# A change to a kernel

A Trainium2 kernel in raw Bass. Each change is traced through the code before it is run; then its result is given, and at the end why.

## The inputs

The reference program's inputs, by name, type and shape:

~~~text
x: float32 [32, 112, 256]
ctx_1024: float32 [32, 375, 256]
mask_BxS2_bf1: bool [32, 375]
L0_attn_wq: float32 [256, 1024]
L0_attn_wk: float32 [256, 1024]
L0_attn_wv: float32 [256, 1024]
L0_attn_wo: float32 [1024, 256]
L0_attn_proj: float32 [64, 64]
L0_attn_w1: float32 [256, 1024]
L0_attn_b1: float32 [1024]
L0_attn_w2: float32 [1024, 256]
L0_attn_b2: float32 [256]
L0_attn_g1: float32 [256]
L0_attn_beta1: float32 [256]
L0_attn_g2: float32 [256]
L0_attn_beta2: float32 [256]
L0_xattn_norm_w: float32 [256]
L0_xattn_norm_b: float32 [256]
L0_xattn_ctx_norm_w: float32 [256]
L0_xattn_ctx_norm_b: float32 [256]
L0_xattn_Wq: float32 [256, 1024]
L0_xattn_Wkv: float32 [256, 2048]
L0_xattn_Wo: float32 [1024, 256]
L0_ffn_Wr: float32 [256, 8]
L0_ffn_br: float32 [8]
L0_ffn_W1: float32 [8, 256, 1024]
L0_ffn_b1: float32 [8, 1024]
L0_ffn_W2: float32 [8, 1024, 256]
L0_ffn_b2: float32 [8, 256]
~~~

## The kernel

This version passes the check below. Parts that the changes do not touch are left out, as marked.

~~~python
from contextlib import ExitStack
import concourse.bass as bass
from concourse import mybir
F32 = mybir.dt.float32
F16 = mybir.dt.float16
BF16 = mybir.dt.bfloat16
U8 = mybir.dt.uint8
ALU = mybir.AluOpType
ACT = mybir.ActivationFunctionType
AXX = mybir.AxisListType.X
P = 128
B, T, D = 32, 112, 256
S2 = 375
H, DH = 16, 64
INNER = H * DH
FF = 1024
KD = D // P
KI = INNER // P
E = 8
# ... lines 20 to 24 left out
GT = G4 * T
JT, JP = 3, S2 // 3
WSCALE = 64.0
UNSCALE = 1.0 / WSCALE
EPS = 1e-5
MASKED = 3.0e38
WCOLS = KD * INNER
def at_least(eng, sem, n):
    if isinstance(n, int) and n <= 0:
        return
    eng.wait_ge(sem, n)
def settle(eng, passed, *waits):
    for sem, n in waits:
        at_least(eng, sem, n)
    eng.sem_inc(passed, 1)
def split_product(pe, out, lhs, rhs, first, last):
    (lh, ll), (rh, rl) = lhs, rhs
    pe.matmul(out, lh, rh, start=first, stop=False)
    pe.matmul(out, lh, rl, start=False, stop=False)
    return pe.matmul(out, ll, rh, start=False, stop=last)
def decoder_kernel(nc, a, out):
    root = ExitStack()
    with root:
        def sem(name):
            return root.enter_context(nc.semaphore(name))
        def sb_in(stack):
            return lambda name, shape, dt: stack.enter_context(nc.sbuf_tensor(name, shape, dt))
        def psum_in(stack):
            return lambda name, shape, dt=F32: stack.enter_context(nc.psum_tensor(name, shape, dt))
        sb = sb_in(root)
        x_sb = sb("x_sb", [T, B, D], F32)
        ident = sb("ident", [P, P], F32)
        half_neg = sb("half_neg", [P, 4], F32)
        consts_done = sem("consts_done")
        passed = sem("passed")
# ... lines 60 to 62 left out
def layer1(nc, a, x_sb, ident, half_neg, consts_done, passed, sb_in, psum_in, sem):
    stack = ExitStack()
    with stack:
        sb, psum = sb_in(stack), psum_in(stack)
        names = ["wq", "wk", "wv", "wo", "w1", "w2"]
        hi = {n: sb(f"a_{n}_hi", [P, WCOLS], F16) for n in names}
        lo = {n: sb(f"a_{n}_lo", [P, WCOLS], F16) for n in names}
# ... lines 70 to 74 left out
        def pair(name, k, c0, n, width):
            c = k * width + c0
            return hi[name][:, c:c + n], lo[name][:, c:c + n]
# ... lines 78 to 82 left out
        h_hi, h_lo = (sb(f"h_{n}", [P, 2, KD, GT], F16) for n in ("hi", "lo"))
# ... lines 84 to 91 left out
        o_hi, o_lo = (sb(f"o_{n}", [P, 2, KI, T], F16) for n in ("hi", "lo"))
# ... lines 93 to 95 left out
        ff_hi, ff_lo = (sb(f"ff_{n}", [P, FT, GT], F16) for n in ("hi", "lo"))
# ... lines 97 to 99 left out
        NPB = 4
        pb = [psum(f"a_pb{i}", [P, 512]) for i in range(NPB)]
        s_ps = [psum(f"a_s{i}", [P, 512]) for i in range(2)]
        o_ps = [psum(f"a_o{i}", [P, 512]) for i in range(2)]
        def several(kind, n):
            return [(kind, i) for i in range(n)]
        PRE = several("T1", KD) + several("Q", KI) + several("K", KI) + several("V", 2 * G4)
        UNITS = G4 * H // 4
        STEPS = UNITS + 8
        VALUES_AT, TURN_AT = 2, 4
        W_AT = 9
# ... lines 111 to 124 left out
        MAIN = (attention_uses(False) + several("Q", KI)[EARLY:] + several("T2", KD) + several("K", KI)
                + several("F", FT) + several("V", 2 * G4) + several("Y", G4))
        LAST = attention_uses(True) + several("T2", KD) + several("F", FT) + several("Y", G4)
        PER = len(MAIN)
# ... lines 129 to 135 left out
        def ready(u):
            return PER * u[0] + u[1] + 1
        def freed(u):
            return PER // NPB * u[0] + u[1] // NPB + 1
        def bank(u):
            return pb[u[1] % NPB]
        def free_of(u):
            return pb_free[u[1] % NPB]
        def is_first(g):
            return isinstance(g, int) and g == 0
        def is_last(g):
            return isinstance(g, int) and g == NG - 1
# ... lines 148 to 152 left out
        pb_ready = sem("a_pb_ready")
        pb_free = [sem(f"a_pb_free{i}") for i in range(NPB)]
# ... lines 155 to 159 left out
        s_ready, s_masked, av_done, rec_done, o_done, o_hi_done = (
            sem(f"a_{n}") for n in ("s_ready", "s_masked", "av_done", "rec_done", "o_done", "o_hi_done"))
# ... lines 162 to 166 left out
            def claim(u):
                at_least(pe, free_of(u), freed(u) - 1)
                return bank(u)
# ... lines 170 to 210 left out
            def values(g, u):
                b, quad = divmod(u, 4)
                pe.wait_ge(s_masked, UNITS * g + u + 1)
                at_least(pe, o_done, UNITS * g + u - 1)
                for i in range(4):
                    mm = pe.matmul(o_ps[u % 2][0:T, i * (DH + 1):(i + 1) * (DH + 1)], sm[0:T + 1, u % NSM, i * T:(i + 1) * T],
                                   v1[0:T + 1, b, 4 * quad + i, :], start=True, stop=True)
                mm.then_inc(av_done, 1)
# ... lines 219 to 346 left out
        def _(dve):
            def ln_stats(ln, b, rows):
                return dve.bn_stats(stats[:, ln, b, :], rows(b))
            def ln_moments(g, ln):
                settle(dve, passed, (stats_done[ln], G4 * (g + 1)))
                for b in range(G4):
                    ins = dve.bn_aggr(mom[:, ln, b, :], stats[:, ln, b, :])
                ins.then_inc(mom_done[ln], 1)
            def ln_rows(g, ln, b, rows, dst):
                if b == 0:
                    dve.wait_ge(rstd_done[ln], g + 1)
                ins = dve.tensor_scalar(dst(b), rows(b), mom[:, ln, b, 0:1], rstd[:, ln, b:b + 1], ALU.subtract, ALU.mult)
# ... lines 359 to 365 left out
            def phi(g, kind, i):
# ... lines 367 to 369 left out
                if kind == "Q":
                    for r in range(2):
                        rows = slice(DH * r, DH * (r + 1))
                        ins = dve.scalar_tensor_tensor(qz[rows, 2 * i + r, :], ps[rows, 0:GT], 0.0, phi_exp[rows, i % 2, :],
                                                       ALU.max, ALU.add)
                else:
                    ins = dve.scalar_tensor_tensor(kt[:, i, :], ps[:, 0:GT], 0.0, phi_exp[:, i % 2, :], ALU.max, ALU.add)
# ... lines 377 to 393 left out
            def out_low(g, j):
                b, half = divmod(j, 2)
                u = use(g, "O", j)
                dve.wait_ge(o_hi_done, UNITS // 2 * g + j + 1)
                dve.tensor_tensor(o_lo[:, b % 2, 4 * half:4 * half + 4, :], bank(u)[:, 0:4 * T].rearrange("p (m t) -> p m t", t=T),
                                  o_hi[:, b % 2, 4 * half:4 * half + 4, :], ALU.subtract).then_inc(free_of(u), 1)
# ... lines 400 to 486 left out
        def _(pool):
            def ln_rstd(g, ln):
                settle(pool, passed, (mom_done[ln], g + 1))
                pool.tensor_scalar(rstd[:, ln, :], mom[:, ln, :, 1], EPS, None, ALU.add).then_inc(eps_done[ln], 1)
                pool.wait_ge(eps_done[ln], g + 1)
                pool.tensor_tensor(rstd[:, ln, :], rstd[:, ln, :], half_neg[0:T, :], ALU.pow).then_inc(rstd_done[ln], 1)
            def body(g):
# ... lines 494 to 500 left out
                pool.tensor_tensor(xsum[:, :, :], x1[:, :, :], x_sb[:, bass.ds(G4 * g, G4), :], ALU.add).then_inc(xs1_done, 1)
                pool.wait_ge(xs1_done, g + 1)
                pool.tensor_tensor(xsum[:, :, :], xsum[:, :, :], b2[:, :].unsqueeze(1).to_broadcast([T, G4, D]),
                                   ALU.add).then_inc(xs_done, 1)
# ... lines 505 to 511 left out
def load_layer1(nc, a, x_sb, ident, half_neg, consts_done, causal, hi, lo, vectors, sb_in, psum_in, sem):
    stack = ExitStack()
    with stack:
        sb, psum = sb_in(stack), psum_in(stack)
# ... lines 516 to 551 left out
        def _(pool):
            pool.memset(proj2[:, :], 0.0).then_inc(p2_zero, 1)
            pool.memset(ident[:, :], 1.0).then_inc(consts_done, 1)
# ... lines 555 to 585 left out
        def _(act):
            for n in range(NT):
                act.wait_ge(turn_ready, n + 1)
                act.activation(turned[:, n, :, :], turn_ps[n % 4][:, :].rearrange("p (i c) -> p i c", c=P),
                               ACT.Identity).then_inc(turn_done, 1)
            for n in range(NT):
                act.wait_ge(fold_ready, n + 1)
                act.activation(folded(hi, n), fold_bank(n), ACT.Identity).then_inc(fold_hi, 1)
            for i, (_, h, _) in enumerate(jobs):
                act.wait_ge(loaded[i % NST], 16 * (i // NST + 1))
                act.activation(h, stage[i % NST][:, :], ACT.Identity, scale=WSCALE).then_inc(hi_done, 1)
        @block.vector
        def _(dve):
            for n in range(NT):
                dve.wait_ge(fold_hi, n + 1)
                dve.tensor_tensor(folded(lo, n), fold_bank(n), folded(hi, n), ALU.subtract).then_inc(fold_lo, 1)
            for i, (_, h, l) in enumerate(jobs):
                dve.wait_ge(hi_done, i + 1)
                dve.scalar_tensor_tensor(l, stage[i % NST][:, :], WSCALE, h, ALU.mult, ALU.subtract).then_inc(lo_done, 1)
def layer2(nc, a, x_sb, ident, half_neg, passed, sb_in, psum_in, sem):
    stack = ExitStack()
    with stack:
        sb, psum = sb_in(stack), psum_in(stack)
        names = ["q", "k", "v", "o"]
        hi = {n: sb(f"b_w{n}_hi", [P, WCOLS], F16) for n in names}
        lo = {n: sb(f"b_w{n}_lo", [P, WCOLS], F16) for n in names}
        gx, bx, gc, bc = (sb(f"b_{n}", [P, KD], F32) for n in ("gx", "bx", "gc", "bc"))
        load_layer2(nc, a, hi, lo, (gx, bx, gc, bc), sb_in, sem)
        def pair(name, k, c0, n, width):
            c = k * width + c0
            return hi[name][:, c:c + n], lo[name][:, c:c + n]
# ... lines 617 to 626 left out
        xn = sb("xn", [T, D], F32)
        cn32 = sb("cn32", [P, KD, S2], F32)
        cn_hi, cn_lo = (sb(f"cn_{n}", [P, 2, KD, SP2], F16) for n in ("hi", "lo"))
        xt32 = sb("xt32", [P, KD, T], F32)
        xt_hi, xt_lo = (sb(f"xt_{n}", [P, 2, KD, T], F16) for n in ("hi", "lo"))
        k2 = sb("k2", [P, 2, H, SP2], F16)
        v2_hi, v2_lo = (sb(f"v2_{n}", [JP, 2, JT, INNER], F16) for n in ("hi", "lo"))
        q2_hi = sb("q2_hi", [P, 2, H, T], F16)
        qz_lo = sb("qz_lo", [P, 2, H, T], F16)
        s_neg = sb("s_neg", [T, 2, S2], F32)
        neg_max = sb("neg_max", [T, 4], F32)
        p32 = sb("p32", [T, 4, S2], F32)
# ... lines 639 to 679 stand in the diff
        zeroed, stats_zeroed = sem("b_zeroed"), sem("b_stats_zeroed")
        pb_ready = sem("b_pb_ready")
        pb_free = [sem(f"b_pb_free{i}") for i in range(NPB)]
# ... lines 683 to 697 stand in the diff
            body(0, 0)
            body(1, 1)
            with eng.Fori(1, B // 2 - 1) as i:
                for par in range(2):
# ... lines 702 to 711 stand in the diff
            def load(n, par):
                settle(sp, passed, (xc_done, n - 1))
                sp.dma_start(ctx[:, par, :, :], a["ctx_1024"][bass.ds(n, 1), :, :].rearrange(
                    "a (p t) d -> p (a t) d", t=JT)).then_inc(ctx_loaded[par], 16)
                settle(sp, passed, (mask_done, n - 1))
# ... lines 717 to 720 left out
            with sp.Fori(1, B // 2) as i:
                for par in range(2):
                    load(2 * i + par, par)
        @block.tensor
        def _(pe):
# ... lines 726 to 741 stand in the diff
            def piece(n, par, s):
                kind, j = PIECES[s]
                if s == PIECES.index(("q", 0)):
                    pe.wait_ge(xt_done, n + 1)
                if s == 0:
                    pe.wait_ge(cn_done, KD * (n + 1))
                ps = claim(use_piece(n, s))
                if kind == "q":
                    for i in range(4):
                        for k in range(KD):
                            mm = split_product(pe, ps[:, i * T:(i + 1) * T], pair("q", k, (4 * j + i) * P, P, INNER),
# ... lines 753 to 757 left out
                else:
                    t, half = divmod(j, 2)
                    cols = slice(t * JP, (t + 1) * JP)
                    for k in range(KD):
                        mm = split_product(pe, ps[0:JP, :], (cn_hi[:, par, k, cols], cn_lo[:, par, k, cols]),
                                           pair("v", k, half * 512, 512, INNER), k == 0, k == KD - 1)
                mm.then_inc(pb_ready, 1)
            def written(n, kind, j):
                use = use_piece(n, PIECES.index((kind, j)))
                pe.wait_ge(pb_free[use[1] % NPB], freed(use))
            def scores(b, par, h):
                written(b, "q", h // 8)
                written(b, "k", h // 2)
                at_least(pe, s_masked, H * b + h - 1)
                ps, keys = s_ps[h % 2][0:T, 0:S2], k2[:, par, h, 0:S2]
                pe.matmul(ps, q2_hi[:, par, h, :], keys, start=True, stop=False)
# ... lines 774 to 782 stand in the diff
                    for j in range(2 * JT):
                        written(b, "v", j)
                pe.wait_ge(pt_lo_done, H * b + h + 1)
                if h % 8 == 0:
                    at_least(pe, o_lo_done, 2 * b + h // 8)
                r, c = DH * (h % 2), (h // 2 % 4) * T
# ... lines 789 to 805 stand in the diff
                    if not is_last(b):
                        piece(b + 1, 1 - par, s)
                    if s + AHEAD < H:
# ... lines 809 to 827 stand in the diff
                piece(0, 0, s)
# ... lines 829 to 851 stand in the diff
                act.wait_ge(pb_ready, ready(use))
                ps = bank(use)
                if kind == "q":
                    for r in range(2):
                        for rows in half_rows:
                            ins = act.activation(q2_hi[rows, par, 8 * j + r:8 * j + 8:2, :],
                                                 ps[half_rows[r], 0:4 * T].rearrange("p (m t) -> p m t", t=T), ACT.Identity,
                                                 scale=UNSCALE * DH ** -0.5)
                elif kind == "k":
                    for r, rows in enumerate(half_rows):
                        ins = act.activation(k2[rows, par, 2 * j + r, 0:S2], ps[rows, 0:S2], ACT.Identity, scale=UNSCALE)
                else:
                    t, half = divmod(j, 2)
                    ins = act.activation(v2_hi[:, par, t, half * 512:(half + 1) * 512], ps[0:JP, :], ACT.Identity, scale=UNSCALE)
                ins.then_inc(piece_hi, 1)
            def softmax_exp(b, h):
                act.wait_ge(s_masked, H * b + h + 1)
                at_least(act, p_norm_done, H * b + h - 3)
                act.activation(p32[:, h % 4, :], s_neg[:, h % 2, :], ACT.Exp, bias=neg_max[:, h % 4:h % 4 + 1], scale=-1.0,
# ... lines 871 to 904 stand in the diff
                piece_high(0, 0, s)
# ... lines 906 to 911 stand in the diff
            def prep_stats(n, par, tiles):
                dve.wait_ge(ctx_loaded[par], 16 * (half_of(n) + 1))
                at_least(dve, mom_done, n)
                for t in tiles:
                    src = ctx[:, par, t, :] if t < JT else x_row(n)
                    ins = dve.bn_stats(stats[0:JP if t < JT else T, t, :], src)
                if JT in tiles:
                    ins.then_inc(stats_done, 1)
            def prep_moments(n):
                settle(dve, passed, (stats_done, n + 1), (shift_neg, n), (xn_done, n))
                for t in range(NT4):
                    ins = dve.bn_aggr(mom[0:JP if t < JT else T, t, :], stats[0:JP if t < JT else T, t, :])
# ... lines 924 to 930 stand in the diff
                use = use_piece(n, s)
                kind, j = PIECES[s]
                dve.wait_ge(piece_hi, NCH * n + s + 1)
                ps = bank(use)
                if kind == "q":
                    for r, rows in enumerate(half_rows):
                        heads = slice(8 * j + r, 8 * j + 8, 2)
                        ins = dve.scalar_tensor_tensor(qz_lo[rows, par, heads, :], ps[rows, 0:4 * T].rearrange("p (m t) -> p m t", t=T),
                                                       UNSCALE * DH ** -0.5, q2_hi[rows, par, heads, :], ALU.mult, ALU.subtract)
                elif kind == "k":
                    for r, rows in enumerate(half_rows):
                        h = 2 * j + r
                        ins = dve.scalar_tensor_tensor(k2[half_rows[1 - r], par, h, 0:S2], ps[rows, 0:S2], UNSCALE,
                                                       k2[rows, par, h, 0:S2], ALU.mult, ALU.subtract)
                else:
                    t, half = divmod(j, 2)
                    cols = slice(half * 512, (half + 1) * 512)
                    ins = dve.scalar_tensor_tensor(v2_lo[:, par, t, cols], ps[0:JP, :], UNSCALE, v2_hi[:, par, t, cols],
                                                   ALU.mult, ALU.subtract)
                ins.then_inc(pb_free[use[1] % NPB], 1)
            def mask_max(b, par, h):
                waits = [(s_ready, H * b + h + 1), (p_exp, H * b + h - 1)]
                if h == 0:
                    waits.append((mask_done, b + 1))
                settle(dve, passed, *waits)
                dve.tensor_tensor_reduce(s_neg[:, h % 2, :], s_ps[h % 2][0:T, 0:S2], mask_bias[:, par, :], -1.0, 3.4e38,
                                         ALU.add, ALU.min, neg_max[:, h % 4:h % 4 + 1]).then_inc(s_masked, 1)
            def sum_reciprocal(b, h):
                dve.wait_ge(p_exp, H * b + h + 1)
# ... lines 960 to 976 stand in the diff
                dve.bn_aggr(z_mom[:, :], z_stats[:, :]).then_inc(z_mom_done, 1)
            def norm_out(b):
                dve.wait_ge(z_rstd_done, b + 1)
# ... lines 980 to 1008 stand in the diff
                            prep_stats(b + 2, par, (STATS_AT.index(s),))
                        if s == 6:
                            prep_moments(b + 2)
                        if s == 8:
                            prep_x(b + 2)
            def half_of(n):
                return n // 2 if isinstance(n, int) else halves[0]
# ... lines 1016 to 1022 left out
            for s in range(NCH):
                piece_low(0, 0, s)
# ... lines 1025 to 1028 left out
            body(0, 0)
            body(1, 1)
            with dve.Fori(1, B // 2 - 1) as i:
                halves[0] = i + 1
                for par in range(2):
# ... lines 1034 to 1039 stand in the diff
            norm_out(B - 1)
        @block.gpsimd
        def _(pool):
            def mask(n, par):
                settle(pool, passed, (mask_loaded[par], 16 * (half_of(n) + 1)),
                       (s_masked, H * (n - 1)))
                pool.tensor_scalar(mask_bias[:, par, :].rearrange("q (t p) -> q t p", t=JT),
                                   mask8[:, par, :].rearrange("q (p t) -> q t p", t=JT), -1.0, MASKED, ALU.add,
                                   ALU.mult).then_inc(mask_done, 1)
            def prep_rstd(n):
                settle(pool, passed, (mom_done, n + 1), (xc_done, n), (xn_done, n))
                pool.tensor_scalar(rstd[:, :], mom[:, :, 1], EPS, None, ALU.add).then_inc(eps_done, 1)
                pool.wait_ge(eps_done, n + 1)
                pool.tensor_tensor(rstd[:, :], rstd[:, :], half_neg[:, :], ALU.pow).then_inc(rstd_done, 1)
                pool.wait_ge(rstd_done, n + 1)
                pool.tensor_tensor(shift[:, :], mom[:, :, 0], rstd[:, :], ALU.mult).then_inc(shift_neg, 1)
                settle(pool, passed, (shift_neg, n + 1))
                pool.tensor_scalar(shift[:, :], shift[:, :], -1.0, None, ALU.mult).then_inc(shift_done, 1)
# ... lines 1058 to 1076 stand in the diff
                pool.tensor_tensor(cn_lo[:, par, k, 0:S2], cn32[:, k, :], cn_hi[:, par, k, 0:S2], ALU.subtract).then_inc(cn_done, 1)
            def residual_rstd(b):
                settle(pool, passed, (z_mom_done, b + 1))
                pool.tensor_scalar(z_rstd[:, :], z_mom[:, 1:2], EPS, None, ALU.add).then_inc(z_eps, 1)
                pool.wait_ge(z_eps, b + 1)
                pool.tensor_tensor(z_rstd[:, :], z_rstd[:, :], half_neg[0:T, 0:1], ALU.pow).then_inc(z_rstd_done, 1)
            def normalise(b, h):
                settle(pool, passed, (p_sum_rec, H * b + h + 1), (t_ready, H * b + h - 3))
                pool.tensor_scalar(p_norm[:, h % 4, :], p32[:, h % 4, :], p_rec[:, h % 4:h % 4 + 1], 0.0, ALU.mult,
                                   ALU.add).then_inc(p_norm_done, 1)
            def body(b, par):
                for s in range(H):
                    if s + 2 < H:
                        normalise(b, s + 2)
                    elif not is_last(b):
# ... lines 1092 to 1098 stand in the diff
                            prep_rstd(b + 2)
                        if s == 7:
# ... lines 1101 to 1108 stand in the diff
            pool.memset(mom[:, :, :], 1.0).then_inc(stats_zeroed, 1)
            pool.memset(qz_lo[:, :, :, :], 0.0).then_inc(zeroed, 1)
            mask(0, 0)
            for n in range(2):
                prep_rstd(n)
                prep_rows(n, n)
                split_x(n, n)
                for k in range(KD):
                    split_ctx(n, n, k)
# ... lines 1118 to 1129 left out
def load_layer2(nc, a, hi, lo, vectors, sb_in, sem):
    stack = ExitStack()
    with stack:
        sb = sb_in(stack)
# ... lines 1134 to 1152 left out
        def _(act):
            for i, (_, n) in enumerate(jobs):
                act.wait_ge(loaded[i % NST], 16 * (i // NST + 1))
                act.activation(hi[n][:, :], stage[i % NST][:, :], ACT.Identity, scale=WSCALE).then_inc(hi_done, 1)
# ... lines 1157 to 1162 left out
def layer3(nc, a, out, x_sb, ident, half_neg, passed, sb_in, psum_in, sem):
    stack = ExitStack()
    with stack:
        sb = sb_in(stack)
# ... lines 1167 to 1172 left out
        FAR = 1024.0
# ... lines 1174 to 1180 left out
        with mid:
# ... lines 1182 to 1189 left out
            route(nc, a, x_sb, ident, passed, wr, br, b1, b2, rev, slot_id, earlier, FAR, probs, place, load_expert, sb_in, psum_in, sem)
            dispatch(nc, x_sb, slot_id, place, gather, buf_hi, buf_lo, sb_in, psum_in, sem)
            experts(nc, passed, w1_raw, w2_raw, w1_loaded, w2_loaded, load_expert, b1, b2, buf_hi, buf_lo, y_t, sb_in, psum_in, sem)
        combine(nc, out, x_sb, ident, half_neg, passed, probs, gather, y_t, sb_in, psum_in, sem)
def route(nc, a, x_sb, ident, passed, wr, br, b1, b2, rev, slot_id, earlier, FAR, probs, place, load_expert, sb_in, psum_in, sem):
    stack = ExitStack()
    with stack:
        sb, psum = sb_in(stack), psum_in(stack)
# ... lines 1198 to 1205 left out
        vec_loaded, const_done, xs_done, turn_ready, xt_done, logit_ready, logit_done = (
            sem(f"r_{n}") for n in ("vec_loaded", "const_done", "xs_done", "turn_ready", "xt_done", "logit_ready", "logit_done"))
# ... lines 1208 to 1215 left out
        def is_first(g):
            return isinstance(g, int) and g == 0
# ... lines 1218 to 1230 left out
        def _(pool):
            for e in range(E):
                ins = pool.memset(rev[:, e:e + 1], float(E - e))
            ins.then_inc(const_done, 1)
            for c in range(CAP):
                ins = pool.memset(slot_id[:, c:c + 1], c - FAR)
            ins.then_inc(const_done, 1)
# ... lines 1238 to 1242 left out
        def _(pe):
            pe.wait_ge(vec_loaded, 16 * (2 + 2 * E))
            def logits_of(g, par):
                pe.wait_ge(xt_done, g + 1)
# ... lines 1247 to 1268 left out
        def _(act):
            def body(g, par):
                act.wait_ge(turn_ready, g + 1)
                at_least(act, logit_ready, g - 1)
                for k in range(KD):
                    ins = act.activation(xt[:, par, k, :], turn_ps[2 * par + k][:, 0:GT], ACT.Identity)
# ... lines 1275 to 1305 left out
            then(dve.tensor_reduce(top["sum"][:, :], w["exp"], AXX, ALU.add))
# ... lines 1307 to 1324 left out
def dispatch(nc, x_sb, slot_id, place, gather, buf_hi, buf_lo, sb_in, psum_in, sem):
    stack = ExitStack()
    with stack:
        sb, psum = sb_in(stack), psum_in(stack)
        x_hi, x_lo = (sb(f"d_x_{n}", [T, 2, G4, D], F16) for n in ("hi", "lo"))
# ... lines 1330 to 1340 left out
        def is_first(g):
            return isinstance(g, int) and g == 0
# ... lines 1343 to 1398 left out
def experts(nc, passed, w1_raw, w2_raw, w1_loaded, w2_loaded, load_expert, b1, b2, buf_hi, buf_lo, y_t, sb_in, psum_in, sem):
    stack = ExitStack()
    with stack:
        sb, psum = sb_in(stack), psum_in(stack)
        FT, HALF = FF // P, ES // 2
        w1_hi, w1_lo, w2_hi, w2_lo = (sb(f"e_{n}", [P, 2, WCOLS], F16) for n in ("w1_hi", "w1_lo", "w2_hi", "w2_lo"))
        h_hi, h_lo = (sb(f"e_h_{n}", [P, FT, ES], F16) for n in ("hi", "lo"))
        NR = 4
        r32 = sb("r32", [P, NR, ES], F32)
        NPB = 4
        pb = [psum(f"e_pb{i}", [P, 2, 512]) for i in range(NPB)]
        USES = FT + KD
        pb_ready = sem("e_pb_ready")
        pb_free = [sem(f"e_pb_free{i}") for i in range(NPB)]
# ... lines 1413 to 1423 left out
        def is_last(i, par):
            return isinstance(i, int) and i == E // 2 - 1 and par == 1
        def ready(i, par, use):
            return 2 * USES * i + USES * par + use + 1
        def freed(i, par, use):
            return 2 * USES // NPB * i + (USES * par + use) // NPB + 1
        def bank(par, use):
            return (USES * par + use) % NPB
# ... lines 1432 to 1497 left out
            def claim(i, par, use):
                at_least(pe, pb_free[bank(par, use)], freed(i, par, use) - 1)
                return pb[bank(par, use)]
# ... lines 1501 to 1529 left out
        sb, psum = sb_in(stack), psum_in(stack)
# ... lines 1531 to 1540 left out
        o_ps = [psum(f"c_o{i}", [P, 512]) for i in range(2)]
        yb_done, gw_done, g_ready, y_ready, gw_t_done, y_n_done, o_ready, z_done = (
            sem(f"c_{n}") for n in ("yb_done", "gw_done", "g_ready", "y_ready", "gw_t_done", "y_n_done", "o_ready", "z_done"))
# ... lines 1544 to 1547 left out
        def is_first(g):
            return isinstance(g, int) and g == 0
# ... lines 1550 to 1688 left out
~~~

## The check

Each version is built for the chip and then run in the instruction-level simulator with its race detector on. The run must end, and the outputs must be finite and agree with the reference within bounds. A version can fail by a data race, a semaphore race, a deadlock, NaN or inf, wrong values, a read of memory that it has not written, or a refusal by the build. The simulator fills memory that was never written with NaN and refuses most reads of bytes that still belong to an earlier tile.

## Change 1, to the kernel above

~~~diff
--- before.py
+++ after.py
@@ -639,41 +639,65 @@
         p_sum = sb("p_sum", [T, 4], F32)
         p_rec = sb("p_rec", [T, 4], F32)
         p_norm = sb("p_norm", [T, 4, S2], F32)
-        pt_hi, pt_lo = (sb(f"pt_{n}", [JP, 2, JT * T], F16) for n in ("hi", "lo"))
+        pt_hi, pt_lo = (sb(f"pt_{n}", [JP, 4, JT * T], F16) for n in ("hi", "lo"))
         o_hi, o_lo = (sb(f"b_o_{n}", [P, KI, T], F16) for n in ("hi", "lo"))
         z = sb("b_z", [T, D], F32)
         z_stats, z_mom, z_rstd = sb("z_stats", [T, 6], F32), sb("z_mom", [T, 2], F32), sb("z_rstd", [T, 1], F32)
         NPB = 3
         pb = [psum(f"b_pb{i}", [P, 512]) for i in range(NPB)]
         s_ps = [psum(f"b_s{i}", [P, 512]) for i in range(2)]
-        t_ps, o_ps, misc_ps = psum("b_t", [P, 512]), psum("b_o", [P, 512]), psum("b_misc", [P, 512])
+        t_ps = [psum(f"b_t{i}", [P, 512]) for i in range(2)]
+        o_ps = psum("b_o", [P, 512])
         PIECES = [(kind, int(n)) for kind, n in ("v0", "k0", "v1", "k1", "q0", "k2", "v2", "k3",
                                                  "v3", "k4", "v4", "k5", "q1", "k6", "v5", "k7")]
         NCH = len(PIECES)
-        STATS_AT = (1, 2, 3, 5)
         half_rows = (slice(0, DH), slice(DH, P))
         AHEAD = 4
-        TURN_AT = (11, 12)
-        PER = NCH + KD
-        PRE = 2 * KD + NCH
-        assert PER % NPB == 0
+        LAG = 2
+        STATS_AT = (1, 2, 3, 5)
+        X_AT, C_AT = (9, 10), (11, 12)
+        W_AT = 4
+        PRE = ([(kind, n, k) for n in range(2) for kind in ("X", "C") for k in range(KD)]
+               + [("P", 0, s) for s in range(NCH)])
+        def body_uses(b):
+            uses = []
+            for s in range(H):
+                if not is_last(b):
+                    uses.append(("P", s))
+                if s == W_AT and not is_first(b):
+                    uses.append(("W", 0))
+                if has_prep(b):
+                    uses += [(kind, at.index(s)) for kind, at in (("X", X_AT), ("C", C_AT)) if s in at]
+            if is_last(b):
+                uses.append(("W", 1))
+            return uses
+        def is_first(b):
+            return isinstance(b, int) and b == 0
+        def is_last(b):
+            return isinstance(b, int) and b == B - 1
         def has_prep(b):
             return not isinstance(b, int) or b + 2 < B
+        PER = len(body_uses(None))
+        assert PER % NPB == 0
+        def use_in(b, item):
+            less = 0 if is_first(b) else PER - len(body_uses(0))
+            if is_last(b):
+                less += PER - len(body_uses(B - 2))
+            return b, len(PRE) - less + body_uses(b).index(item)
         def use_piece(n, s):
-            if isinstance(n, int) and n == 0:
-                return 0, 2 * KD + s
-            b = n - 1
-            return b, PRE + s + (sum(s > at for at in TURN_AT) if has_prep(b) else 0)
-        def use_turn(n, k):
-            if isinstance(n, int) and n < 2:
-                return 0, KD * n + k
-            return n - 2, PRE + TURN_AT[k] + 1 + k
+            return (0, PRE.index(("P", 0, s))) if is_first(n) else use_in(n - 1, ("P", s))
+        def use_turn(n, kind, k):
+            return (0, PRE.index((kind, n, k))) if isinstance(n, int) and n < 2 else use_in(n - 2, (kind, k))
+        def use_out(b):
+            return use_in(b, ("W", 1)) if is_last(b) else use_in(b + 1, ("W", 0))
         def ready(use):
             return use[0] * PER + use[1] + 1
         def freed(use):
             return use[0] * (PER // NPB) + use[1] // NPB + 1
         def bank(use):
             return pb[use[1] % NPB]
+        def free_of(use):
+            return pb_free[use[1] % NPB]
         ctx_loaded = [sem(f"b_ctx_loaded{i}") for i in range(2)]
         mask_loaded = [sem(f"b_mask_loaded{i}") for i in range(2)]
         mask_m1, mask_done = sem("b_mask_m1"), sem("b_mask_done")
@@ -683,15 +707,15 @@
         piece_hi = sem("b_piece_hi")
         stats_done, mom_done, eps_done, rstd_done, shift_neg, shift_done = (
             sem(f"b_{n}") for n in ("stats_done", "mom_done", "eps_done", "rstd_done", "shift_neg", "shift_done"))
-        xc_done, xn_done, xt_ready, xt_turned, xt_hi_done, xt_done = (
-            sem(f"b_{n}") for n in ("xc_done", "xn_done", "xt_ready", "xt_turned", "xt_hi_done", "xt_done"))
+        xc_done, xn_done, xt_hi_done, xt_done = (
+            sem(f"b_{n}") for n in ("xc_done", "xn_done", "xt_hi_done", "xt_done"))
         cn_hi_done, cn_done = sem("b_cn_hi_done"), sem("b_cn_done")
         s_ready, s_masked, p_exp, p_sum_rec, p_norm_done = (
             sem(f"b_{n}") for n in ("s_ready", "s_masked", "p_exp", "p_sum_rec", "p_norm_done"))
         t_ready, pt_hi_done, pt_lo_done, av_done, o_hi_done, o_lo_done = (
             sem(f"b_{n}") for n in ("t_ready", "pt_hi_done", "pt_lo_done", "av_done", "o_hi_done", "o_lo_done"))
-        wo_ready, z_done, z_stats_done, z_mom_done, z_eps, z_rstd_done, x_done = (
-            sem(f"b_{n}") for n in ("wo_ready", "z_done", "z_stats_done", "z_mom_done", "z_eps", "z_rstd_done", "x_done"))
+        z_stats_done, z_mom_done, z_eps, z_rstd_done, x_done = (
+            sem(f"b_{n}") for n in ("z_stats_done", "z_mom_done", "z_eps", "z_rstd_done", "x_done"))
         def x_row(b):
             return x_sb[:, bass.ds(b, 1), :].rearrange("p a d -> p (a d)")
         def batches(eng, body):
@@ -702,10 +726,6 @@
                     body(2 * i + par, par)
             body(B - 2, 0)
             body(B - 1, 1)
-        def is_first(b):
-            return isinstance(b, int) and b == 0
-        def is_last(b):
-            return isinstance(b, int) and b == B - 1
         block = stack.enter_context(nc.Block())
         @block.sync
         def _(sp):
@@ -726,16 +746,13 @@
             def claim(use):
                 at_least(pe, pb_free[use[1] % NPB], freed(use) - 1)
                 return bank(use)
-            def turn_x(n):
+            def turn_x(n, k):
                 pe.wait_ge(xn_done, n + 1)
-                at_least(pe, z_done, n - 2)
-                at_least(pe, xt_turned, n)
-                for k in range(KD):
-                    mm = pe.transpose(misc_ps[:, k * T:(k + 1) * T], xn[:, k * P:(k + 1) * P], ident[0:T, 0:T])
-                mm.then_inc(xt_ready, 1)
+                ps = claim(use_turn(n, "X", k))
+                pe.transpose(ps[:, 0:T], xn[:, k * P:(k + 1) * P], ident[0:T, 0:T]).then_inc(pb_ready, 1)
             def turn_ctx(n, k):
                 pe.wait_ge(xc_done, n + 1)
-                ps = claim(use_turn(n, k))
+                ps = claim(use_turn(n, "C", k))
                 for t in range(JT):
                     mm = pe.transpose(ps[:, t * JP:(t + 1) * JP], xc[:, t, k * P:(k + 1) * P], ident[0:JP, 0:JP])
                 mm.then_inc(pb_ready, 1)
@@ -774,9 +791,9 @@
                 pe.matmul(ps, qz_lo[:, par, h, :], keys, start=False, stop=True).then_inc(s_ready, 1)
             def turn_scores(b, h):
                 pe.wait_ge(p_norm_done, H * b + h + 1)
-                at_least(pe, pt_lo_done, H * b + h)
+                at_least(pe, pt_lo_done, H * b + h - 1)
                 for t in range(JT):
-                    mm = pe.transpose(t_ps[0:JP, t * T:(t + 1) * T], p_norm[:, h % 4, t * JP:(t + 1) * JP], ident[0:T, 0:T])
+                    mm = pe.transpose(t_ps[h % 2][0:JP, t * T:(t + 1) * T], p_norm[:, h % 4, t * JP:(t + 1) * JP], ident[0:T, 0:T])
                 mm.then_inc(t_ready, 1)
             def values(b, par, h):
                 if h == 0:
@@ -789,17 +806,16 @@
                 for t in range(JT):
                     cols = slice(h * DH, (h + 1) * DH)
                     mm = split_product(pe, o_ps[r:r + DH, c:c + T], (v2_hi[:, par, t, cols], v2_lo[:, par, t, cols]),
-                                       (pt_hi[:, h % 2, t * T:(t + 1) * T], pt_lo[:, h % 2, t * T:(t + 1) * T]),
+                                       (pt_hi[:, h % 4, t * T:(t + 1) * T], pt_lo[:, h % 4, t * T:(t + 1) * T]),
                                        t == 0, t == JT - 1)
                 mm.then_inc(av_done, 1)
             def out_rows(b):
                 pe.wait_ge(o_lo_done, 2 * b + 2)
-                at_least(pe, xt_turned, min(b + 3, B) if isinstance(b, int) else b + 3)
-                at_least(pe, z_done, b)
+                ps = claim(use_out(b))
                 for m in range(KI):
-                    mm = split_product(pe, misc_ps[0:T, 0:D], (o_hi[:, m, :], o_lo[:, m, :]), pair("o", m, 0, D, D),
+                    mm = split_product(pe, ps[0:T, 0:D], (o_hi[:, m, :], o_lo[:, m, :]), pair("o", m, 0, D, D),
                                        m == 0, m == KI - 1)
-                mm.then_inc(wo_ready, 1)
+                mm.then_inc(pb_ready, 1)
             def body(b, par):
                 for s in range(H):
                     turn_scores(b, s)
@@ -809,19 +825,20 @@
                         scores(b, par, s + AHEAD)
                     elif not is_last(b):
                         scores(b + 1, 1 - par, s + AHEAD - H)
-                    if s > 0:
-                        values(b, par, s - 1)
+                    if s >= LAG:
+                        values(b, par, s - LAG)
                     elif not is_first(b):
-                        values(b - 1, 1 - par, H - 1)
-                    if s == 3 and not is_first(b):
+                        values(b - 1, 1 - par, s - LAG + H)
+                    if s == W_AT and not is_first(b):
                         out_rows(b - 1)
                     if has_prep(b):
-                        if s == 10:
-                            turn_x(b + 2)
-                        if s in TURN_AT:
-                            turn_ctx(b + 2, TURN_AT.index(s))
+                        if s in X_AT:
+                            turn_x(b + 2, X_AT.index(s))
+                        if s in C_AT:
+                            turn_ctx(b + 2, C_AT.index(s))
             for n in range(2):
-                turn_x(n)
+                for k in range(KD):
+                    turn_x(n, k)
                 for k in range(KD):
                     turn_ctx(n, k)
             for s in range(NCH):
@@ -829,23 +846,23 @@
             for h in range(AHEAD):
                 scores(0, 0, h)
             batches(pe, body)
-            values(B - 1, 1, H - 1)
+            for h in range(H - LAG, H):
+                values(B - 1, 1, h)
             out_rows(B - 1)
         @block.scalar
         def _(act):
-            def x_columns(n):
-                act.wait_ge(xt_ready, n + 1)
+            def x_columns(n, k):
+                use = use_turn(n, "X", k)
+                act.wait_ge(pb_ready, ready(use))
                 at_least(act, xt_done, n)
-                for k in range(KD):
-                    ins = act.activation(xt32[:, k, :], misc_ps[:, k * T:(k + 1) * T], ACT.Identity, bias=bx[:, k:k + 1],
-                                         scale=gx[:, k:k + 1])
-                ins.then_inc(xt_turned, 1)
+                act.activation(xt32[:, k, :], bank(use)[:, 0:T], ACT.Identity, bias=bx[:, k:k + 1],
+                               scale=gx[:, k:k + 1]).then_inc(free_of(use), 1)
             def ctx_columns(n, k):
-                use = use_turn(n, k)
+                use = use_turn(n, "C", k)
                 act.wait_ge(pb_ready, ready(use))
                 at_least(act, cn_done, KD * (n - 1) + k + 1)
                 act.activation(cn32[:, k, :], bank(use)[:, 0:S2], ACT.Identity, bias=bc[:, k:k + 1],
-                               scale=gc[:, k:k + 1]).then_inc(pb_free[use[1] % NPB], 1)
+                               scale=gc[:, k:k + 1]).then_inc(free_of(use), 1)
             def piece_high(n, par, s):
                 use = use_piece(n, s)
                 kind, j = PIECES[s]
@@ -871,34 +888,38 @@
                                accum_out=p_sum[:, h % 4:h % 4 + 1]).then_inc(p_exp, 1)
             def turned_high(b, h):
                 act.wait_ge(t_ready, H * b + h + 1)
-                at_least(act, av_done, H * b + h - 1)
-                act.activation(pt_hi[:, h % 2, :], t_ps[0:JP, 0:JT * T], ACT.Identity).then_inc(pt_hi_done, 1)
+                at_least(act, av_done, H * b + h - 3)
+                act.activation(pt_hi[:, h % 4, :], t_ps[h % 2][0:JP, 0:JT * T], ACT.Identity).then_inc(pt_hi_done, 1)
             def out_high(b, half):
                 act.wait_ge(av_done, H * b + 8 * half + 8)
-                if half == 0:
-                    at_least(act, wo_ready, b)
+                if half == 0 and not is_first(b):
+                    act.wait_ge(pb_ready, ready(use_out(b - 1)))
                 act.activation(o_hi[:, 4 * half:4 * half + 4, :], o_ps[:, 0:4 * T].rearrange("p (m t) -> p m t", t=T),
                                ACT.Identity).then_inc(o_hi_done, 1)
             def body(b, par):
                 for s in range(H):
-                    if s == 1 and not is_first(b):
+                    if s == LAG and not is_first(b):
                         out_high(b - 1, 1)
-                    if s == 9:
+                    if s == LAG + 8:
                         out_high(b, 0)
                     if s + 2 < H:
                         softmax_exp(b, s + 2)
                     elif not is_last(b):
                         softmax_exp(b + 1, s + 2 - H)
-                    turned_high(b, s)
+                    if s >= 1:
+                        turned_high(b, s - 1)
+                    elif not is_first(b):
+                        turned_high(b - 1, H - 1)
                     if not is_last(b):
                         piece_high(b + 1, 1 - par, s)
                     if has_prep(b):
-                        if s == 11:
-                            x_columns(b + 2)
-                        if s - 1 in TURN_AT:
-                            ctx_columns(b + 2, TURN_AT.index(s - 1))
+                        if s - 1 in X_AT:
+                            x_columns(b + 2, X_AT.index(s - 1))
+                        if s - 1 in C_AT:
+                            ctx_columns(b + 2, C_AT.index(s - 1))
             for n in range(2):
-                x_columns(n)
+                for k in range(KD):
+                    x_columns(n, k)
                 for k in range(KD):
                     ctx_columns(n, k)
             for s in range(NCH):
@@ -906,6 +927,7 @@
             for h in range(2):
                 softmax_exp(0, h)
             batches(act, body)
+            turned_high(B - 1, H - 1)
             out_high(B - 1, 1)
         @block.vector
         def _(dve):
@@ -924,7 +946,8 @@
                 ins.then_inc(mom_done, 1)
             def prep_x(n):
                 dve.wait_ge(rstd_done, n + 1)
-                at_least(dve, xt_ready, n)
+                if not is_first(n):
+                    dve.wait_ge(pb_ready, ready(use_turn(n - 1, "X", KD - 1)))
                 dve.tensor_scalar(xn[:, :], x_row(n), mom[0:T, JT, 0:1], rstd[0:T, JT:JT + 1], ALU.subtract,
                                   ALU.mult).then_inc(xn_done, 1)
             def piece_low(n, par, s):
@@ -960,17 +983,18 @@
                 dve.reciprocal(p_rec[:, h % 4:h % 4 + 1], p_sum[:, h % 4:h % 4 + 1]).then_inc(p_sum_rec, 1)
             def turned_low(b, h):
                 dve.wait_ge(pt_hi_done, H * b + h + 1)
-                dve.tensor_tensor(pt_lo[:, h % 2, :], t_ps[0:JP, 0:JT * T], pt_hi[:, h % 2, :],
+                dve.tensor_tensor(pt_lo[:, h % 4, :], t_ps[h % 2][0:JP, 0:JT * T], pt_hi[:, h % 4, :],
                                   ALU.subtract).then_inc(pt_lo_done, 1)
             def out_low(b, half):
                 dve.wait_ge(o_hi_done, 2 * b + half + 1)
                 dve.tensor_tensor(o_lo[:, 4 * half:4 * half + 4, :], o_ps[:, 0:4 * T].rearrange("p (m t) -> p m t", t=T),
                                   o_hi[:, 4 * half:4 * half + 4, :], ALU.subtract).then_inc(o_lo_done, 1)
             def residual(b):
-                dve.wait_ge(wo_ready, b + 1)
+                use = use_out(b)
+                dve.wait_ge(pb_ready, ready(use))
                 at_least(dve, x_done, b)
-                dve.scalar_tensor_tensor(z[:, :], misc_ps[0:T, 0:D], UNSCALE, x_row(b), ALU.mult, ALU.add).then_inc(z_done, 1)
-                dve.wait_ge(z_done, b + 1)
+                dve.scalar_tensor_tensor(z[:, :], bank(use)[0:T, 0:D], UNSCALE, x_row(b), ALU.mult, ALU.add).then_inc(free_of(use), 1)
+                dve.wait_ge(free_of(use), freed(use))
                 dve.bn_stats(z_stats[:, :], z[:, :]).then_inc(z_stats_done, 1)
             def residual_moments(b):
                 settle(dve, passed, (z_stats_done, b + 1))
@@ -980,29 +1004,31 @@
                 dve.tensor_scalar(x_row(b), z[:, :], z_mom[:, 0:1], z_rstd[:, :], ALU.subtract, ALU.mult).then_inc(x_done, 1)
             def body(b, par):
                 for s in range(H):
-                    if s > 0 and not is_last(b):
-                        piece_low(b + 1, 1 - par, s - 1)
-                    if s == 0 and not is_first(b):
-                        piece_low(b, par, NCH - 1)
-                    if s == 1 and not is_first(b):
-                        out_low(b - 1, 1)
-                    if s == 9:
-                        out_low(b, 0)
                     if s + 3 < H:
                         mask_max(b, par, s + 3)
                     elif not is_last(b):
                         mask_max(b + 1, 1 - par, s + 3 - H)
-                    turned_low(b, s)
+                    if s == LAG and not is_first(b):
+                        out_low(b - 1, 1)
+                    if s == LAG + 8:
+                        out_low(b, 0)
+                    if s >= 1:
+                        turned_low(b, s - 1)
+                        if not is_last(b):
+                            piece_low(b + 1, 1 - par, s - 1)
+                    elif not is_first(b):
+                        turned_low(b - 1, H - 1)
+                        piece_low(b, par, NCH - 1)
                     if s + 2 < H:
                         sum_reciprocal(b, s + 2)
                     elif not is_last(b):
                         sum_reciprocal(b + 1, s + 2 - H)
                     if not is_first(b):
-                        if s == 4:
+                        if s == W_AT + 1:
                             residual(b - 1)
-                        if s == 5:
+                        if s == W_AT + 2:
                             residual_moments(b - 1)
-                        if s == 7:
+                        if s == W_AT + 4:
                             norm_out(b - 1)
                     if has_prep(b):
                         if s in STATS_AT:
@@ -1034,6 +1060,7 @@
                     body(2 * i + par, par)
             body(B - 2, 0)
             body(B - 1, 1)
+            turned_low(B - 1, H - 1)
             out_low(B - 1, 1)
             residual(B - 1)
             residual_moments(B - 1)
@@ -1058,19 +1085,19 @@
             def prep_rows(n, par):
                 waits = [(shift_done, n + 1)]
                 if not is_first(n):
-                    waits.append((pb_ready, ready(use_turn(n - 1, KD - 1))))
+                    waits.append((pb_ready, ready(use_turn(n - 1, "C", KD - 1))))
                 settle(pool, passed, *waits)
                 for t in range(JT):
                     ins = pool.tensor_scalar(xc[:, t, :], ctx[:, par, t, :], rstd[0:JP, t:t + 1], shift[0:JP, t:t + 1],
                                              ALU.mult, ALU.add)
                 ins.then_inc(xc_done, 1)
             def split_x(n, par):
-                settle(pool, passed, (xt_turned, n + 1))
+                settle(pool, passed, *((free_of(u), freed(u)) for u in (use_turn(n, "X", k) for k in range(KD))))
                 pool.tensor_copy(xt_hi[:, par, :, :], xt32[:, :, :]).then_inc(xt_hi_done, 1)
                 pool.wait_ge(xt_hi_done, n + 1)
                 pool.tensor_tensor(xt_lo[:, par, :, :], xt32[:, :, :], xt_hi[:, par, :, :], ALU.subtract).then_inc(xt_done, 1)
             def split_ctx(n, par, k):
-                use = use_turn(n, k)
+                use = use_turn(n, "C", k)
                 settle(pool, passed, (pb_free[use[1] % NPB], freed(use)))
                 pool.tensor_copy(cn_hi[:, par, k, 0:S2], cn32[:, k, :]).then_inc(cn_hi_done, 1)
                 pool.wait_ge(cn_hi_done, KD * n + k + 1)
@@ -1092,7 +1119,7 @@
                         normalise(b + 1, s + 2 - H)
                     if s == 0 and not is_last(b):
                         mask(b + 1, 1 - par)
-                    if s == 6 and not is_first(b):
+                    if s == W_AT + 3 and not is_first(b):
                         residual_rstd(b - 1)
                     if has_prep(b):
                         if s == 6:
@@ -1101,8 +1128,8 @@
                             prep_rows(b + 2, par)
                         if s == 12:
                             split_x(b + 2, par)
-                        if s - 2 in TURN_AT:
-                            split_ctx(b + 2, par, TURN_AT.index(s - 2))
+                        if s - 2 in C_AT:
+                            split_ctx(b + 2, par, C_AT.index(s - 2))
             def half_of(n):
                 return n // 2 if isinstance(n, int) else halves[par_of[0]]
             halves, par_of = [None, None], [0]
~~~

### Trace

1. Hunks in order.
 - Buffers: `pt_hi`/`pt_lo` go from 2 to 4 slots; `t_ps` becomes two banks; `misc_ps` goes.
 - Numbering: new `LAG`, `X_AT`, `C_AT`, `W_AT`, list `PRE`, `body_uses`, `use_in`, `use_out`, `free_of`.
 - Semaphores `xt_ready`, `xt_turned`, `wo_ready`, `z_done` go; `pb_ready` and `pb_free` take over.
 - PE: `turn_x(n, k)` and `out_rows` use `pb`; values lag by 2; `turn_scores` waits one head less.
 - ACT: `x_columns(n, k)`, `turned_high` a step later, `out_high` at s=2 and s=10.
 - DVE: body reordered, `turned_low` a step later, residual at 5, 6 and 8.
 - Pool: `split_x`, `split_ctx`, `prep_rows`, `residual_rstd` at s=7.

2. Space and legality. PSUM is 3 `pb` + 2 `s_ps` + 2 `t_ps` + 1 `o_ps` = 8 banks of 2 KiB, exactly what the Trainium skill gives per partition. SBUF grows by 2·2·336·2 = 2688 B per partition. The printed tensors plus a guess for lines 617–626 come to about 180 KB, far below the roughly 208 KiB usable. GpSimd gets no PSUM operand: `split_x` still reads `xt32`.

3. Use numbering. `body_uses(None)` has 16 P + 1 W + 2 X + 2 C = 21, and 21 % 3 = 0. `PRE` has 2·4 + 16 = 24. Body 0 has 20 uses at 24..43. Body 1 has `less` = 1, so it starts at 21 + 23 = 44. Body 2 starts at 65, and a symbolic b gives 21b + 23, which agrees. Body 30 starts at 653 and has 17 uses (no prep); body 31 has `less` = 1 + 4, so 651 + 19 = 670. No gap appears.
 Can a symbolic index name body 0, where `less` should be 0? The earliest loop body is 2, and the farthest look back is `use_turn(n - 1, ...)` with n = b+2, which is `use_in(b - 1)`, body 1. It cannot.

4. Order of uses against the PE stream. In a step PE issues `piece`, then `out_rows` at s=4, then X at 9, 10 and C at 11, 12; `body_uses` appends P, W, X, C. The prologue issues X0, X1, C0, C1 per n, as `PRE` does. Body 31 issues W0 at s=4 and W1 after the values. Each use has one `then_inc(pb_ready, 1)`, and the Trainium skill states that matmuls complete in program order, so `ready` counts exactly.

5. Do ACT and DVE increments of one `pb_free` mix up counts? The next use of a bank is written only after `claim` waits for `freed(use) - 1`, and its release follows that write through `pb_ready`. So releases of a bank are strictly serial. In `residual`, the wait on `free_of(use)` at `freed(use)` is met only by its own increment, so `z` has landed before `bn_stats`.

6. Do the three banks deadlock around the extra uses? Around W: P3, P4, W, P5, P6, P7. P5 needs P3 (DVE s=4), P6 needs P4 (DVE s=5), P7 needs W (DVE s=5, residual).
 Around prep: P9 a, X0 b, P10 c, X1 a, P11 b, C0 c, P12 a, C1 b, P13 c.
 - X1 on PE s=10 needs `piece_low(9)` on DVE s=10. That follows `mask_max(13)` (scores at PE s=9), `out_low(b, 0)` and `turned_low(9)` (transposed at PE s=9). None needs X1.
 - `out_low(b, 0)` needs `out_high` at ACT s=10, which needs `values(7)` from PE s=9.
 - P11 needs X0, freed by ACT s=10 after P10. P12 needs X1, freed at ACT s=11. C0 needs `piece_low(10)`, DVE s=11; C1 needs `piece_low(11)`, DVE s=12, whose inputs come from PE s=11.
 - P13 needs C0, freed by ACT s=12.
 No cycle.

7. Values at lag 2. `values(b, 8)` at s=10 wants `o_lo_done` ≥ 2b+1, from DVE s=10. `values(b, 0)` at s=2 wants 2b, from `out_low(b - 1, 1)` at DVE s=2, itself after `values(b - 1, 15)` at PE s=1. Those need `pt_lo` of head 15, from DVE s=0. `out_rows(b - 1)` at s=4 follows. At the end PE issues values 14 and 15 while ACT and DVE issue `turned_*(B-1, 15)`. All meet.

8. Can the longer lag let a new piece overwrite `v2` too early? `values(b-1, 14)` and 15 run in body b at s=0 and s=1, after P0, whose ACT writes `v2_hi[:, 1-par, 0, 0:512]`. Heads 14 and 15 read columns 896..1023. `v1`, which does write 512..1023, is P2 at PE s=2, after `values(b-1, 15)`, and ACT waits on its `pb_ready`. P1 is `k0`. The order holds by one step.

9. `pt` and `t_ps` slots. `turned_high` of head h waits `av_done` ≥ 16b+h-3, meaning head h-4 read its slot h%4. `turn_scores` waits `pt_lo_done` ≥ 16b+h-1, meaning head h-2 left bank h%2. 16 is a multiple of both, so indices agree over bodies. DVE reads a bank after `pt_hi_done`; ACT moves to the other bank, and PE refills only after DVE. No bank collision. All 336 read columns of 125 rows are written first by three transposes.

10. `o_hi`, `o_lo`, `o_ps`. `out_high(b, 0)` waits `ready(use_out(b - 1))`, so `out_rows(b-1)` has read both halves; half 1 comes later on ACT, and `out_low` comes through `o_hi_done`. PE returns to `o_ps` only by `o_lo_done`.

11. Row preparation. `x_columns` waits `xt_done` ≥ n before overwriting `xt32`; `split_x` waits for both X releases. `prep_x` waits for `ready(use_turn(n - 1, "X", KD - 1))`, so `xn` is free. `xt_hi[par]` and `cn_hi[par]` were read by pieces in body b-1, before the turns in body b. `prep_rows` waits for the last C turn of n-1 before rewriting `xc`.

12. Residual chain. PE W at s=4, DVE 5 and 6, pool 7, DVE 8. `residual` waits `x_done` ≥ b, so `z`, `z_mom` and `z_rstd` of the previous row are spent. At DVE s=8 `norm_out` precedes `prep_x`, whose `rstd_done` comes from pool s=6; X0 is at PE s=9. No loop.

13. Prologue. Uses 0..7 take banks 0,1,2,0,1,2,0,1. `turn_x(1, 0)` needs `xn_done` 2, which needs `prep_rstd(1)` on pool after `split_ctx(0, 1)`; that needs only ACT's release of use 3. DVE lines 1016–1022 and pool lines 1118–1129 are left out and are not relied on.

14. PSUM accumulation. `out_rows` has one group in its own bank, started at m=0, with nothing else interleaved in that bank; stale bits from other uses are cleared by the start, as the Trainium skill describes for the whole bank in the quadrants written.

15. Weighing. The riskiest new access is the later read of `v2` by heads 14 and 15 beside the next batch's pieces; P2 being issued after `values(b - 1, 1 - par, s - LAG + H)` at s=1 closes it. Second is the shared bank numbering, closed by the agreeing offsets of step 3. No fault is found, so the forecast is that the version passes.

Verdict before the run: it passes the check (chance of passing: 88 in 100).

### Result

The version passed the check.

## Why change 1 passed

A near version deadlocked:

~~~text
DeadlockException: Deadlock detected!
simulate(): machine quiescent with 40 timeline(s) still parked — deadlock:
  core 0 I-10262: parked on SemWait { wait: SyncWait { sync_type: semaphore, id: 167, ant_name: Some("b_pb_ready"), wait_mode: sem_ge_imm, wait_value: Some(675), wait_reg: None }, receive_overhead_ns: 11 }
  core 0 I-11097: parked on SemWait { wait: SyncWait { sync_type: semaphore, id: 187, ant_name: Some("b_p_sum_rec"), wait_mode: sem_ge_imm, wait_value: Some(505), wait_reg: None }, receive_overhead_ns: 8 }
[cut]
~~~

From that version to this one:

~~~diff
--- before.py
+++ after.py
@@ -679,7 +679,10 @@
             return not isinstance(b, int) or b + 2 < B
         PER = len(body_uses(None))
-        assert PER % NPB == 0 and len(body_uses(0)) == PER - 1
+        assert PER % NPB == 0
         def use_in(b, item):
-            return b, len(PRE) - (0 if is_first(b) else 1) + body_uses(b).index(item)
+            less = 0 if is_first(b) else PER - len(body_uses(0))
+            if is_last(b):
+                less += PER - len(body_uses(B - 2))
+            return b, len(PRE) - less + body_uses(b).index(item)
         def use_piece(n, s):
             return (0, PRE.index(("P", 0, s))) if is_first(n) else use_in(n - 1, ("P", s))
~~~

The easiest place to break is the `pb` numbering in body 31, after body 30 skips its four X and C uses. `PER` is 21 and `PRE` holds 24. Body 0 takes 20 uses, bodies 1 to 29 take 21 each, body 30 takes 17 and body 31 two: 672 increments of `pb_ready`. `less += PER - len(body_uses(B - 2))` adds 4 to the 1 already taken off, so `use_in(31, ("W", 0))` is `(31, 19)` and `ready` gives 671.

The near version subtracted only 1: `(31, 23)`, ready 675, more than the 672 increments the program holds. I-10262 is parked on exactly that `b_pb_ready` 675, likely `residual(30)` on DVE at s=5 of body 31. I-11097 waits for `b_p_sum_rec` 505, which is 16·31+8+1, likely `normalise(31, 8)`; DVE would post that at s=6, after the stalled residual.

The same offset misleads `claim`: index 23 is bank 2 and asks for 224 releases, while only 223 uses land there before W, so PE should stop as well (computed; those message lines are cut). The deciding rule comes from the code and the message: a wait must not exceed the increments that will be issued.

On a chip. No chip run of this version is shown, and a pass in the simulator leaves that open.

The trace in hindsight. Step 3 decided it: it numbers body 30 from 653 and body 31 from 670, the very offset that the near version missed, and step 4 checks PE's issue order against it. The result settles that the three shared banks do not deadlock around W, X and C (step 6) and that the `v2` reads at lag 2 are ordered in the simulator (step 8). The SBUF sum in step 2 includes a guess for lines 617–626, and step 13's prologue touches left-out DVE and pool lines. Step 15 ranks `v2` first and the numbering second; the near run failed at the numbering.

To carry over. When a shared bank ring is indexed by a formula per loop body, count the uses of each irregular body, the next-to-last included, and compare the last body's `ready` and `claim` values with the total increments issued.
